# Sort-phase duplicate masks moved from GPSIMD to VectorE with wider rank matmuls, plus a tighter static slot schedule for the second layer

A Trainium2 kernel in raw Bass, reviewed for correctness before it was run.

## The reference

~~~python
import numpy as np
import jax
import jax.numpy as jnp
def _softmax(x, axis=-1):
    return jax.nn.softmax(x, axis=axis)
def _gelu(x):
    return jax.nn.gelu(x, approximate=True)
def _silu(x):
    return jax.nn.silu(x)
def _sigmoid(x):
    return jax.nn.sigmoid(x)
def _layernorm(x, axis=-1, eps=1e-05):
    m = jnp.mean(x, axis=axis, keepdims=True)
    v = jnp.var(x, axis=axis, keepdims=True)
    return (x - m) / jnp.sqrt(v + eps)
def _scatter_add(tgt, idx, src, axis=0):
    return tgt.at[idx].add(src)
def _segment_sum(src, seg, n):
    return jax.ops.segment_sum(src, seg, n)
kernel_name = 'mk_gnn_resnorm_d2_gnn_r8_fe4812'
def setup_inputs(seed: int=0):
    np.random.seed(seed)
    _w = jnp.asarray
    def _rec_inputs():
        import jax
        import jax.numpy as jnp
        _gk = jax.random.key(seed)
        x = -0.0002117 + 1 * jax.random.normal(jax.random.fold_in(_gk, 1), (12500, 256), jnp.float32)
        src = jax.random.randint(jax.random.fold_in(_gk, 2), (200000,), 0, 12500, jnp.int32)
        dst = jax.random.randint(jax.random.fold_in(_gk, 3), (200000,), 0, 12500, jnp.int32)
        _o = jnp.argsort(dst, stable=True)
        src = src[_o]
        dst = dst[_o]
        edge_weight = jax.random.uniform(jax.random.fold_in(_gk, 13), (200000,), jnp.float32, 0.0, 1)
        return (x, src, dst, edge_weight)
    x, src, dst, edge_weight = _rec_inputs()
    def _L0_gnn_setup():
        import jax, jax.numpy as jnp
        import numpy as np
        N = 12500
        E = 200000
        DIN = 256
        DOUT = 128
        H = 4
        DH = DOUT // H
        ORDER = 1
        EPS = 1e-09
        NEG_SLOPE = 0.2
        def _leaky(x):
            return jnp.where(x >= 0, x, NEG_SLOPE * x)
        key = jax.random.key(seed)
        ks = jax.random.split(key, 8)
        feat_in = jax.random.normal(ks[0], (N, DIN), jnp.float32)
        row = jax.random.randint(ks[1], (E,), 0, N)
        col = jax.random.randint(ks[2], (E,), 0, N)
        adj_vals = jax.random.uniform(ks[3], (E,), jnp.float32)
        W = jax.random.normal(ks[4], (ORDER + 1, H, DIN, DH), jnp.float32) * 0.05
        b = jnp.zeros((ORDER + 1, H, DH), jnp.float32)
        att = jax.random.normal(ks[5], (ORDER, H, 2 * DH), jnp.float32) * 0.05
        scale = jnp.ones((ORDER + 1, H, DH), jnp.float32)
        offset = jnp.zeros((ORDER + 1, H, DH), jnp.float32)
        return {'feat_in': feat_in, 'row': row, 'col': col, 'adj_vals': adj_vals, 'W': W, 'b': b, 'att': att, 'scale': scale, 'offset': offset}
    _L0_gnn_all = _L0_gnn_setup()
    _L0_gnn_in = {k: v for k, v in _L0_gnn_all.items() if k in ('W', 'b', 'att', 'scale', 'offset')}
    del _L0_gnn_all
    def _L1_gnn_setup():
        import jax, jax.numpy as jnp
        import numpy as np
        N_NODES = 1250
        N_EDGES = 40000
        IN_DIM = 256
        OUT_DIM = 256
        LN_EPS = 1e-05
        key = jax.random.key(seed)
        ks = jax.random.split(key, 4)
        x = jax.random.normal(ks[0], (N_NODES, IN_DIM), dtype=jnp.float32)
        edge_index = jax.random.randint(ks[1], (2, N_EDGES), 0, N_NODES, dtype=jnp.int64)
        W_msg = jax.random.normal(ks[2], (2 * IN_DIM, OUT_DIM), dtype=jnp.float32) / np.sqrt(2 * IN_DIM)
        b_msg = jnp.zeros((OUT_DIM,), dtype=jnp.float32)
        W_upd = jax.random.normal(ks[3], (IN_DIM + OUT_DIM, OUT_DIM), dtype=jnp.float32) / np.sqrt(IN_DIM + OUT_DIM)
        b_upd = jnp.zeros((OUT_DIM,), dtype=jnp.float32)
        gamma = jnp.ones((OUT_DIM,), dtype=jnp.float32)
        beta = jnp.zeros((OUT_DIM,), dtype=jnp.float32)
        return {'x': x, 'edge_index': edge_index, 'W_msg': W_msg, 'b_msg': b_msg, 'W_upd': W_upd, 'b_upd': b_upd, 'gamma': gamma, 'beta': beta}
    _L1_gnn_all = _L1_gnn_setup()
    _L1_gnn_in = {k: v for k, v in _L1_gnn_all.items() if k in ('W_msg', 'b_msg', 'W_upd', 'b_upd', 'gamma', 'beta')}
    del _L1_gnn_all
    return {'x': x, 'src': src, 'dst': dst, 'edge_weight': edge_weight, 'L0_gnn_W': _L0_gnn_in['W'], 'L0_gnn_b': _L0_gnn_in['b'], 'L0_gnn_att': _L0_gnn_in['att'], 'L0_gnn_scale': _L0_gnn_in['scale'], 'L0_gnn_offset': _L0_gnn_in['offset'], 'L1_gnn_W_msg': _L1_gnn_in['W_msg'], 'L1_gnn_b_msg': _L1_gnn_in['b_msg'], 'L1_gnn_W_upd': _L1_gnn_in['W_upd'], 'L1_gnn_b_upd': _L1_gnn_in['b_upd'], 'L1_gnn_gamma': _L1_gnn_in['gamma'], 'L1_gnn_beta': _L1_gnn_in['beta']}
def reference(x, src, dst, edge_weight, L0_gnn_W, L0_gnn_b, L0_gnn_att, L0_gnn_scale, L0_gnn_offset, L1_gnn_W_msg, L1_gnn_b_msg, L1_gnn_W_upd, L1_gnn_b_upd, L1_gnn_gamma, L1_gnn_beta):
    import jax
    import jax.numpy as jnp
    def _L0_gnn_ref(feat_in, row, col, adj_vals, W, b, att, scale, offset):
        import jax, jax.numpy as jnp
        import numpy as np
        N = 12500
        E = 200000
        DIN = 256
        DOUT = 128
        H = 4
        DH = DOUT // H
        ORDER = 1
        EPS = 1e-09
        NEG_SLOPE = 0.2
        def _leaky(x):
            return jnp.where(x >= 0, x, NEG_SLOPE * x)
        feat = jax.nn.relu(jnp.einsum('nd,ohdk->ohnk', feat_in, W) + b[:, :, None, :])
        feat_self = feat[0]
        feat_nei = feat[1]
        a_self, a_neigh = (att[0, :, :DH], att[0, :, DH:])
        att_s = _leaky(jnp.einsum('hnk,hk->hn', feat_self, a_self))
        att_n = _leaky(jnp.einsum('hnk,hk->hn', feat_nei, a_neigh))
        edge_w = (att_s[:, row] + att_n[:, col]) * adj_vals
        msgs = edge_w[..., None] * feat_nei[:, col, :]
        agg = jax.vmap(lambda m: jax.ops.segment_sum(m, row, num_segments=N))(msgs)
        feat = jnp.stack([feat_self, agg], axis=0)
        mean = feat.mean(axis=-1, keepdims=True)
        var = feat.var(axis=-1, keepdims=True) + EPS
        feat = (feat - mean) * scale[:, :, None, :] * jax.lax.rsqrt(var) + offset[:, :, None, :]
        per_order = feat.transpose(0, 2, 1, 3).reshape(ORDER + 1, N, H * DH)
        feat_out = jnp.concatenate([per_order[o] for o in range(ORDER + 1)], axis=1)
        return feat_out
    def _L1_gnn_ref(x, edge_index, W_msg, b_msg, W_upd, b_upd, gamma, beta):
        import jax, jax.numpy as jnp
        import numpy as np
        N_NODES = 1250
        N_EDGES = 40000
        IN_DIM = 256
        OUT_DIM = 256
        LN_EPS = 1e-05
        row, col = (edge_index[0], edge_index[1])
        msg_in = jnp.concatenate([x[row], x[col]], axis=-1)
        messages = jax.nn.relu(msg_in @ W_msg + b_msg)
        aggregated = jax.ops.segment_sum(messages, col, num_segments=x.shape[0])
        h = jax.nn.relu(jnp.concatenate([x, aggregated], axis=-1) @ W_upd + b_upd)
        mu = jnp.mean(h, axis=-1, keepdims=True)
        var = jnp.mean(jnp.square(h - mu), axis=-1, keepdims=True)
        return (h - mu) * jax.lax.rsqrt(var + LN_EPS) * gamma + beta
    edge_index = jnp.stack([src, dst])
    x = _layernorm(x + _L0_gnn_ref(x, src, dst, edge_weight, L0_gnn_W, L0_gnn_b, L0_gnn_att, L0_gnn_scale, L0_gnn_offset), axis=-1)
    x = _layernorm(x + _L1_gnn_ref(x, edge_index, L1_gnn_W_msg, L1_gnn_b_msg, L1_gnn_W_upd, L1_gnn_b_upd, L1_gnn_gamma, L1_gnn_beta), axis=-1)
    return x
_drawn_inputs = setup_inputs
def setup_inputs(seed=0):
    import zlib
    import numpy as np
    out = dict(_drawn_inputs(seed))
    spreads = {'L0_gnn_b': (0.0, 0.1),
     'L0_gnn_scale': (1.0, 0.2),
     'L0_gnn_offset': (0.0, 0.1),
     'L1_gnn_b_msg': (0.0, 0.1),
     'L1_gnn_b_upd': (0.0, 0.511),
     'L1_gnn_gamma': (1.0, 0.2),
     'L1_gnn_beta': (0.0, 0.1)}
    factors = {}
    for name, (base, spread) in spreads.items():
        noise = np.random.default_rng([zlib.crc32(name.encode()), seed]).standard_normal(out[name].shape)
        drawn = base * np.exp(spread * noise) if base else spread * noise
        out[name] = jnp.asarray(drawn.astype(out[name].dtype))
    for name, factor in factors.items():
        out[name] = (out[name] * factor).astype(out[name].dtype)
    return out
~~~

## The kernel before

This version passed the check below.

Parts that the change does not touch are left out, as marked.

~~~python
import concourse.bass as bass
from concourse import mybir
from contextlib import ExitStack
f32 = mybir.dt.float32
i32 = mybir.dt.int32
bf16 = mybir.dt.bfloat16
f16 = mybir.dt.float16
ALU = mybir.AluOpType
ACT = mybir.ActivationFunctionType
AX = mybir.AxisListType
N = 12500
E = 200000
NT = 98
NP = 49
LASTR = N - 97 * 128
NROW = NT * 128
CH = 1563
CROWS = 1664
NS = 1664
NGT = NS // 4
NG = 407
NC = 13
NH = 7
BL = 3
NB = 108
LANES = 116
COLS = 16
BE = LANES * COLS
NBC = NB * COLS
PC = 15
SLOT = 128 * PC
FW = 132
RW = FW + 2
PIECE = 5
NQ = 4
NPIECE = NQ * 128
MROWS = 210560
NGA = NT * NQ
NPART = 6
SH = COLS - 1 + COLS
LS = 125
LOOK = 3
DEEP = 10
EVS = ((0, 3), (3, 6), (6, 9), (9, 12), (12, 15))
NE = len(EVS)
HALVES = ((0, 9), (9, PC))
C_ID, C_IO, C_LT, C_PID, C_STEP, C_DUMP, C_LIM = 0, 128, 256, 384, 385, 398, 400
C_RK = C_LIM + NB
C_M1 = C_RK + 1
CW = C_M1 + 1
M16, M1, M64 = 201326592.0, 12582912.0, 805306368.0
AW = 12160
A_M = 3
A_ROW = A_M + 2
A_CNT = A_ROW + 4
A_FLAG = A_CNT + 2
A_TILE = A_FLAG + 8 + 14 + 2 + 4 + 1
A_CHUNK = A_TILE + 4
A_LOC = A_CHUNK + 13 + 1
P_TILE, P_NODE, P_DST = 11, 12, 16
S_PREP = P_DST + 1
B_DONE = 4
LAG = 2
I_NP = 3
I_NPT = I_NP + 1
I_PRE = I_NPT + 4
I_D = I_PRE + 2
I_DONE = I_D + 5
T_FLAG = 9
T_DONE = T_FLAG + 1
U_KEYS = {"u0": 4, "u1": 3}
U_EDGE = {"u0": 13, "u1": 12}
U_ROOT = 2 + 16
U_NORM = 7 + U_ROOT
U_X1 = 11 + U_ROOT + U_NORM
U_MID = U_X1 + 2
U_FIN = 5 + 2 * U_NORM
FIRSTS = [(2, c0, min(c0 + 4, NC)) for c0 in range(0, NC, 4)]
TABS = [(kind, c0, min(c0 + 4, NC)) for kind in range(2) for c0 in range(0, NC, 4)]
SHARED = {"b_" + n: ("s_" + m, NB) for n, m in (("hs", "oh"), ("me", "pr"), ("mm", "rk"), ("rc", "L"), ("rv", "F"), ("s2", "lb"), ("sc", "eq"),
                                                ("sq", "or"), ("var", "tot"), ("xc", "ts"), ("z", "L2"), ("y", "l2"))}
SHARED.update({"d_xt" + g: ("a_xt" + g, 16 * (13 if g == "0" else 12)) for g in "012"})
SHARED.update({"f_" + n: ("d_" + m, NP) for n, m in (("oh", "ar"), ("m", "hs"), ("acc", "me"), ("ag", "xc"), ("qe", "rv"),
                                                     ("ot", "s2"), ("re", "sc"), ("sq", "z"))})
SHARED.update({"g_" + n: ("d_" + m, NP) for n, m in (("re", "re"), ("at", "lk"), ("tr", "u"), ("mm", "mm"), ("sq", "sq"), ("add", "x"),
                                                     ("r1", "rc"), ("v1", "var"))})
SHARED.update({"g_gm": ("a_gm", NP)})
SHARED.update({"g_" + n: ("b_" + n, NP) for n in ("rn", "sr", "r2", "v2")})
SHARED.update({"g_" + n: ("b_" + m, 2 * NP) for n, m in (("n1", "nm"), ("b1", "bn"), ("a1", "ag"))})
SHARED.update({f"f_g{g + 4}": (f"e_g{g}", 16 * ((NGA - g + 3) // 4)) for g in range(4)})
SHARED.update({"e_" + n: ("s_" + m, NB) for n, m in (("d", "val"), ("oh", "q"), ("it", "c"), ("mk", "oc"), ("ix", "od"), ("ti", "df"))})
SHARED.update({"u0v": ("s_id", 3 * NB), "u1v": ("s_pt", 2 * NB), "ufv": ("s_cn", NB), "u0g": ("s_fw0", 8 * NB), "u1g": ("s_fw1", 8 * NB)})
SHARED.update({"ump": ("u0p", 2 * 1600), "u1p": ("s_val", NB + NGA), "ufp": ("ip", 3), "umv": ("tb", T_DONE), "u_w": ("u_l", 96)})
SHARED.update({"b_tr": ("a_mm", NP), "b_xt": ("a_hi", NP), "b_x": ("a_lo", NP), "b_xb": ("a_r", NP), "b_pq": ("a_m", NP)})
SHARED.update({"g_qm": ("s_tr", 4 * NB), "g_qc": ("s_sel", 4 * NB), "g_xq": ("tab", 16 * 8)})
def wait(e, sem, v):
    if isinstance(v, int):
        if v > 0:
            e.wait_ge(sem, v)
    else:
        e.wait_ge(sem, v)
def drive(e, total, u, body, head=1, tail=0):
    for j in range(total):
        body(j, j % u, j // u)
def looped(e, total, body, tail=0):
    body(0, 0, 0)
    with e.Fori(1, total - tail) as i:
        body(i, 0, i)
    for j in range(total - tail, total):
        body(j, 0, j)
def owned(g):
    for j in (g // 8 - 1, g // 8):
        if 0 <= j < NP and g - 8 * j < 12:
            yield j, g - 8 * j
LAST_ROW = [33 * (p + 1) + 11 for p in range(NP)]
FIRST_B = [8 * p + 12 for p in range(NP)]
B_STEPS = 22
E_END = FIRST_B[NP - 1] + B_STEPS
FIRST_F = [-(-n // 4) + 3 for n in LAST_ROW]
F_STEPS = 18
F_END = FIRST_F[NP - 1] + F_STEPS
def placed(first, steps, hurry):
    at = {}
    for p in range(NP):
        start, per = hurry.get(p, (steps, 1))
        for o in range(steps):
            g = first[p] + (o if o < start else start + (o - start) // per)
            at.setdefault(g, []).append((p, o))
    return at
AT_B = placed(FIRST_B, B_STEPS, {NP - 5: (14, 2), NP - 4: (8, 2), NP - 3: (0, 2), NP - 2: (0, 3)})
QL = 4
SPAN = 11
AT_F = placed(FIRST_F, F_STEPS, {NP - 4: (8, 2), NP - 3: (0, 2), NP - 2: (0, 3)})
# ... lines 134 to 150 left out
def gnn(nc, x, xT, src, dst, ew, srcB, dstB, ewB, dst0, W0, b0, att, scale, offset, Wm, bm, Wu, bu, gam, bet, cst, out):
    ctx = ExitStack()
    with ctx:
        def sb(name, shape, dt=f32):
            return ctx.enter_context(nc.sbuf_tensor(name, shape, dt))
        sems = {}
        def S(name):
            name = SHARED[name][0] if name in SHARED else name
            if name not in sems:
                sems[name] = ctx.enter_context(nc.semaphore("q_" + name))
# ... lines 161 to 166 left out
        def dram(name, shape, dt=f32):
            return nc.dram_tensor(name, shape, dt).ap()
# ... lines 169 to 206 left out
        A = sb("arena", [128, AW])
# ... lines 208 to 226 left out
        PS = [ctx.enter_context(nc.psum_tensor(f"ps{i}", [128, 512], f32)) for i in range(8)]
# ... lines 228 to 231 left out
        def go(e):
            gate(e, s_gate[e.engine])
        def q4(ap):
            return ap.rearrange("p (a b) -> p a b", a=4)
        def q2(ap):
            return ap.rearrange("p (a b) -> p a b", a=2)
        def b16(v):
            return v.bitcast(bf16)
        def h16(v):
            return v.bitcast(f16)
        def grid(v, n):
            return v.rearrange("p (a b) -> p a b", b=n)
        tabN, tabS, tabK = (grid(tabs[:, k * NGT * 4:(k + 1) * NGT * 4], 4) for k in range(3))
# ... lines 245 to 253 left out
        tileA = take(NBC).bitcast(i32)
        g13, h13 = (v[:, 0:NC * NT].rearrange("p (a b) -> p a b", a=NC) for v in (junk, junk2))
        tfp = grid(h16(take(NBC)), 2)
        tpad = grid(h16(take(NB * SH // 2)), SH)
        iotaH = h16(take(NT // 2))
        iotaB = b16(take(64))
        ngc = b16(take(COLS // 2))
        utb, sel, id16 = (h16(take(64)) for _ in range(3))
        idb = b16(take(64))
        LB = [h16(take(NT // 2)) for _ in range(2)]
        LB2 = [h16(take(NT // 2)) for _ in range(2)]
        TOTS = [h16(take(64)) for _ in range(2)]
        EQ = [grid(h16(take(COLS * (COLS - 1) // 2)), COLS - 1) for _ in range(2)]
        RKP, U2 = (take(COLS) for _ in range(2))
        QD, CD = (grid(b16(take(COLS)), 2) for _ in range(2))
        DD = [grid(b16(take(COLS)), 2) for _ in range(2)]
        TMP = take(COLS)
        CNT = take(NB)
        take = carve(flat, 9856)
        dst_i = take(1600).bitcast(i32)
        gS = take(NC, 128)
        row_i = gS.rearrange("p a b -> p (a b)")[:, 0:1600].bitcast(i32)
        gD = take(NC, 128)
        payp = b16(take(NBC * NPART)).rearrange("p (c a t) -> p c a t", a=NPART, t=2)
        take = carve(flat)
        OHR = [b16(take(COLS * 64)).rearrange("p (c n) -> p c n", n=128) for _ in range(2)]
        VAL = [b16(take(COLS * NPART * COLS // 2)).rearrange("p (c n) -> p c n", n=NPART * COLS) for _ in range(2)]
        OHD = [b16(take(PC * 64)).rearrange("p (c n) -> p c n", n=128)]
        OHC = grid(b16(take(COLS * COLS // 2)), COLS)
        take = carve(flat, 256)
        vt = take(1600)
        NPA, NPC, NPQ, SI = (take(NB) for _ in range(4))
        NPT, DB, HU = (take(NT) for _ in range(3))
        kb, chk = (take(1) for _ in range(2))
        take = carve(tabs[:, :])
        OHS = [grid(h16(take(NT * COLS // 2)), NT) for _ in range(3)]
        PR = [grid(h16(take(NT * COLS // 2)), NT) for _ in range(2)]
        OHD.append(b16(take(PC * 64)).rearrange("p (c n) -> p c n", n=128))
        take = carve(scr[:, :])
        SELT = [b16(take(COLS * 64)).rearrange("p (c n) -> p c n", n=128) for _ in range(2)]
        SPL = [b16(take(3 * FW)).rearrange("p (b n) -> p b n", b=2) for _ in range(3)]
        RS = take(2, FW)
# ... lines 296 to 303 left out
        MK = h16(take(NPIECE // 2))
# ... lines 305 to 318 left out
        WI = take(NB).bitcast(i32)
# ... lines 320 to 324 left out
        TS = [take(2, FW) for _ in range(4)]
        UN = take(2, 128)
        FWN = [b16(take(3 * FW // 2)) for _ in range(2)]
# ... lines 328 to 331 left out
        PT = [take(NPART - 1, COLS) for _ in range(4)]
        MSG = [raw[:, k * PC * RW:(k + 1) * PC * RW].rearrange("p (c w) -> p c w", w=RW) for k in range(2)]
# ... lines 334 to 336 left out
        GB = [take(PIECE, RW) for _ in range(4)]
        US = take(2, 128)
        SQ0 = take(2, 128)
        SW = [take(PIECE, 256) for _ in range(2)]
        take(8320 - 8312)
        X1 = [take(2, 256) for _ in range(2)]
        XN = take(2, 256)
        XT1 = take(4, 128)
        PB = take(2, 256)
# ... lines 346 to 355 left out
        LBC = [b16(take(BL * 256)) for _ in range(2)]
        take = carve(scr[:, 0:4096])
        OT1 = [take(4, 128) for _ in range(2)]
        UH = [take(2, 256) for _ in range(3)]
        AT = take(4, 128)
        XTL = [take(4, 128) for _ in range(2)]
        take = carve(scr[:, 0:4096])
        SW.append(take(PIECE, 256))
        OHW = [take(PIECE, 128) for _ in range(3)]
        IT = [take(128) for _ in range(3)]
        TI = take(NT, NQ).bitcast(i32)
        XR = scr[:, 4096:4608].rearrange("p (a b) -> p a b", a=2)
        XTQ = q4(w0[:, :, :].rearrange("p a b -> p (a b)"))
        def turn(H, ring):
            return ring[H % len(ring)]
        QB = PS[0:3]
        AB = PS[3:7]
        PG = PS[7]
        WU = q4(wm[:, :, :].rearrange("p a b -> p (a b)"))
        WUB = wm[:, :, 0:256]
        GM, BB = attb[:, :], scb[:, :]
# ... lines 377 to 393 left out
        def sb2(p, a, n):
            return small[:, 2 + p % 2, a:a + n]
        def bc2(ap):
            return ap.unsqueeze(1).to_broadcast([128, 2, ap.shape[1]])
        hb = [128, 2, 4, 32]
        def h4(ap):
            return ap.rearrange("p b (h d) -> p b h d", h=4)
        def bh(ap):
            return ap.rearrange("p (b h) -> p b h", b=2)
        def four(rows, j):
# ... lines 404 to 587 left out
        def _(e):
# ... lines 589 to 591 left out
            e.memset(onesb[:, :], 1.0).then_inc(s_pad, 1)
            e.memset(tpad[:, :, 0:COLS - 1], -2.0).then_inc(S("s_tp"), 1)
            for k in range(4):
                e.wait_ge(s_const, 16)
                e.tensor_scalar(i512[:, 128 * k:128 * (k + 1)], iota, 128.0 * k, None, ALU.add).then_inc(S("s_i5"), 1)
            e.wait_ge(s_A, A_ROW)
            e.indirect_dma_start(out=row_i[0:NT + 1, :], out_offset=None, in_=dst.rearrange("(p c) -> p c", p=125),
                                 in_offset=bass.IndirectOffsetOnAxis(ap=ri[0:NT + 1, :], axis=0)).then_inc(S("Ar"), 16)
            e.wait_ge(S("s_prep"), P_TILE)
            e.tensor_copy(tpad[0:LANES, :, COLS - 1:SH], grid(tileA[0:LANES], COLS)).then_inc(S("s_tp"), 1)
            L = slice(0, LANES)
            def sort(j):
                q = j - 8
                if 0 <= q < NB:
# ... lines 606 to 608 left out
                    e.indirect_dma_start(out=FWN[q % 2], out_offset=None, in_=d_ts[0:256 * (k + 1), :],
                                         in_offset=bass.IndirectOffsetOnAxis(ap=WI[:, q:q + 1], axis=0)).then_inc(S(f"s_fw{q % 2}"), 16)
                q = j - 9
                if 0 <= q < NB:
                    waitn(e, "s_pt", 2 * (q + 1))
                    for h in range(2):
                        waitn(e, f"s_st{q % 2}{h}", 16 * (q // 2))
                    P = PT[q % 4]
                    e.tensor_tensor(MSG[q % 2][:, :, FW], P[:, 0, 0:PC], P[:, 1, 0:PC], ALU.add).then_inc(S("s_id"), 1)
                    waitn(e, "s_id", 3 * q)
                    e.tensor_tensor(TMP, P[:, 4, :], P[:, 3, :], ALU.add).then_inc(S("s_id"), 1)
                    waitn(e, "s_id", 3 * q + 2)
                    e.tensor_tensor(MSG[q % 2][:, :, FW + 1], P[:, 2, 0:PC], TMP[:, 0:PC], ALU.add).then_inc(S("s_id"), 1)
                q = j - 2
                if 0 <= q < NB:
                    waitn(e, "s_ts", q + 1)
                    e.tensor_copy(CNT[0:NT, q:q + 1], TOTS[q % 2][0:NT, 0:1]).then_inc(S("s_cn"), 1)
                    e.wait_ge(S("s_tp"), 2)
                    waitn(e, "s_F", q - 1)
                    t = tpad[L, q, :]
                    b15 = [LANES, COLS, COLS - 1]
                    before = bass.AP(tensor=t.tensor, offset=t.offset, ap=[t.ap[0], [1, COLS], [1, COLS - 1]])
                    e.tensor_tensor(EQ[q % 2][L], t[:, COLS - 1:SH].unsqueeze(2).to_broadcast(b15), before, ALU.subtract).then_inc(S("s_df"), 1)
                    waitn(e, "s_df", q + 1)
                    e.tensor_scalar(EQ[q % 2][L], EQ[q % 2][L], 0.0, None, ALU.is_equal).then_inc(S("s_eq"), 1)
                if j == 7:
                    e.wait_ge(s_tab, 16 * 8)
                    e.wait_ge(s_A, A_CHUNK)
                if 0 <= j - 7 < 2 * NC:
                    k, cc = (j - 7) // NC, (j - 7) % NC
                    t, d = ((dstF, gD.bitcast(i32)), (srcF, gS.bitcast(i32)))[k]
                    e.indirect_dma_start(out=d[:, cc, :], out_offset=None, in_=t,
                                         in_offset=bass.IndirectOffsetOnAxis(ap=cI[:, cc:cc + 1], axis=1)).then_inc(S(f"Ag{k}"), 16)
            sorting(sort)
            stored_m(e)
            e.wait_ge(S("s_lz"), 32)
            def gath0(g):
# ... lines 646 to 648 left out
                e.indirect_dma_start(out=GB[g % 4].rearrange("p a b -> p (a b)"), out_offset=None, in_=runs_m,
                                     in_offset=bass.IndirectOffsetOnAxis(ap=TI[:, t, i:i + 1], axis=1)).then_inc(S(f"e_g{g % 4}"), 16)
            for g in range(NGA):
                gath0(g)
# ... lines 653 to 657 left out
            def gath(j, g, i):
                waitn(e, "f_ag", 2 * (j - 7))
                for k in range(4):
                    e.indirect_dma_start(out=G1[j % 8][:, k, :], out_offset=None, in_=d_p,
                                         in_offset=bass.IndirectOffsetOnAxis(ap=tabS[:, j, k:k + 1], axis=0)).then_inc(S(f"f_g{j % 8}"), 16)
            drive(e, NG, 4, gath)
            def slow():
# ... lines 665 to 670 left out
                def clear(j, g, i):
                    for a in (acc0, acc1):
                        e.dma_start(a[bass.ds(j * 128, 128), :], zer[:, :]).then_inc(S("u_z"), 16)
                looped(e, NT + 1, clear)
                e.wait_ge(S("u_z"), 32 * (NT + 1))
                def edges(name, tables, acc):
                    def one(j, g, i):
                        waitn(e, name + "v", j * U_EDGE[name] + U_KEYS[name])
                        go(e)
                        for t, k, o in tables:
                            e.indirect_dma_start(out=o[0:LS, :], out_offset=None, in_=t,
                                                 in_offset=bass.IndirectOffsetOnAxis(ap=k[0:LS, :], axis=0)).then_inc(S(name + "g"), 16)
                        waitn(e, name + "v", j * U_EDGE[name] + U_EDGE[name])
                        go(e)
# ... lines 685 to 689 left out
                def middle(j, g, i):
                    waitn(e, "u_s", 48 * j)
                    waitn(e, "umv", j * U_MID)
                    go(e)
                    e.dma_start(vA, acc0[bass.ds(j * 128, 128), :]).then_inc(S("u_m"), 16)
                    e.dma_start(vX, d_xp[bass.ds(j * 128, 128), :]).then_inc(S("u_m"), 16)
                    waitn(e, "umv", j * U_MID + U_X1)
                    go(e)
                    e.dma_start(d_x1[bass.ds(j * 128, 128), :], vN).then_inc(S("u_s"), 16)
                    waitn(e, "umv", j * U_MID + U_MID)
                    go(e)
                    e.dma_start(d_p[bass.ds(j * 128, 128), :], vPQ[:, 0:256]).then_inc(S("u_s"), 16)
                    e.dma_start(d_q[bass.ds(j * 128, 128), :], vPQ[:, 256:512]).then_inc(S("u_s"), 16)
                looped(e, NT, middle)
                e.wait_ge(S("u_s"), 48 * NT)
# ... lines 705 to 707 left out
                def final(j, g, i):
                    waitn(e, "u_o", 16 * j)
                    waitn(e, "ufv", j * U_FIN)
                    go(e)
                    e.dma_start(vA, acc1[bass.ds(j * 128, 128), :]).then_inc(S("u_m"), 16)
                    e.dma_start(vX, d_x1[bass.ds(j * 128, 128), :]).then_inc(S("u_m"), 16)
                    waitn(e, "ufv", j * U_FIN + U_FIN)
                    go(e)
                    if known(j, lambda j: j == NT - 1):
                        e.dma_start(out[(NT - 1) * 128:N, :], vN[0:LASTR, :]).then_inc(S("u_o"), 16)
                    else:
                        e.dma_start(out[bass.ds(j * 128, 128), :], vN).then_inc(S("u_o"), 16)
                looped(e, NT, final, tail=1)
                e.wait_ge(S("u_o"), 16 * NT)
            unsorted(e, "pool_u", slow)
        @block.scalar
        def _(e):
            def doubled(v):
                return v.unsqueeze(2).to_broadcast([LANES, NBC, 2])
            L = slice(0, LANES)
# ... lines 728 to 732 left out
            def parts(j):
# ... lines 734 to 744 left out
                if j in (38, 42):
                    h = (j - 38) // 4
                    e.wait_ge(s_A, A_LOC)
                    waitn(e, "lc", 16 * h)
                    n = min(NH, NC - h * NH)
                    e.activation(grid(locT[:, 0:n * 128], 128), gD[:, h * NH:h * NH + n, :], ACT.Copy).then_inc(S("lt"), 1)
            def block(n):
                kind, c0, c1 = (TABS + FIRSTS)[n]
# ... lines 753 to 760 left out
            def evict(q, k):
                c0, c1 = EVS[k]
                waitn(e, "s_ex", NE * q + k + 1)
                waitn(e, f"s_st{q % 2}{0 if k < 3 else 1}", 16 * (q // 2))
                e.activation(MSG[q % 2][:, c0:c1, 0:FW], grid(PS[6 + (NE * q + k) % 2][:, 0:(c1 - c0) * FW], FW), ACT.Copy).then_inc(S("s_ev"), 1)
            def upright(q, k):
                waitn(e, "s_tr", 4 * q + k + 1)
# ... lines 768 to 958 left out
        def _(e):
            e.wait_ge(s_pad, 4)
            e.wait_ge(s_A, A_M)
            e.matmul(PS[6][0:NT + 1, 0:1], before[0:125, 0:NT + 1], ones[0:125, 0:1], start=True, stop=True).then_inc(s_Ap, 1)
            e.wait_ge(s_const, 16)
            def totals():
                e.wait_ge(s_A, A_CNT)
                e.matmul(PS[7][:, 0:NT + 1], ones[0:NT + 1, :], diag[0:NT + 1, 0:NT + 1], start=True, stop=True).then_inc(s_Ap, 1)
            def block(n):
                kind, c0, c1 = (TABS + FIRSTS)[n]
                e.wait_ge(s_A, A_LOC + 1)
                wait(e, s_At, n)
                for cc in range(c0, c1):
# ... lines 972 to 981 left out
            L = slice(0, LANES)
# ... lines 983 to 995 left out
            def sort(j):
# ... lines 997 to 1004 left out
                if 0 <= b < NB:
                    waitn(e, "s_lb", b + 1)
                    waitn(e, "s_ts", b - 1)
                    e.matmul(PS[b % 2][0:NT, 128:256], LB[b % 2], sel, start=True, stop=True).then_inc(S("s_tot"), 1)
                if 0 <= x < NB:
                    expand(x, 1)
# ... lines 1011 to 1020 left out
                if 0 <= b < NB:
# ... lines 1022 to 1024 left out
                    e.matmul(v, TOTS[b % 2][0:NT, :], utb[0:NT, 0:NT], start=True, stop=False)
                    e.matmul(v, id16, LB[b % 2], start=False, stop=True).then_inc(S("s_L2"), 1)
                if 0 <= r < NB:
                    turned(r, 2)
# ... lines 1029 to 1032 left out
                    waitn(e, "a_re", k)
                    waitn(e, "s_pt", 2 * (j - 6))
                    waitn(e, f"a_xt{k % 4}", 16 * (k // 4 + 1))
                    for h in range(2):
                        m = half(PS[3][:, 256 + h * 128:256 + (h + 1) * 128], XT0[k % 4], h, 128, 0)
                    m.then_inc(S("a_mm"), 1)
                if 0 <= x < NB:
                    expand(x, 3)
                if 0 <= f < NB:
                    waitn(e, "s_rk", f)
                    waitn(e, "s_eq", f + 1)
                    waitn(e, "s_pr", f + 1)
                    o = grid(PS[2][:, 0:7 * COLS], 7)
                    e.matmul(o, id16[L, :], EQ[f % 2][L, :, 0:7], start=True, stop=False)
                    e.matmul(o, id16[L, :], EQ[f % 2][L, :, 7:14], start=False, stop=False)
                    e.matmul(o[:, :, 0:1], id16[L, :], EQ[f % 2][L, :, 14:15], start=False, stop=False)
                    for k in range(NT // 7):
                        m = e.matmul(o, id16[L, :], PR[f % 2][L, :, 7 * k:7 * k + 7], start=False, stop=(k == NT // 7 - 1))
                    m.then_inc(S("s_F"), 1)
                if 0 <= r < NB:
                    turned(r, 3)
                if 0 <= x < NB:
                    expand(x, 4)
                if 0 <= q < NB:
                    waitn(e, "a_re", min(j + 1 - LAG, NP))
                    waitn(e, "s_pt", 2 * q)
                    waitn(e, "s_val", q + 1)
                    for cc in range(COLS):
                        m = e.matmul(PS[3][:, 0:NPART * COLS], OHR[q % 2][L, cc, :], VAL[q % 2][L, cc, :],
                                     start=(cc == 0), stop=(cc == COLS - 1))
# ... lines 1063 to 1066 left out
            e.wait_ge(s_w, 16 * 6)
            e.wait_ge(S("ix"), I_NP)
            e.matmul(PS[0][0:NB, 0:NT], CNT[0:NT, :], ltri[0:NT, 0:NT], start=True, stop=True)
            e.matmul(PS[0][0:NB, 128:128 + NT], NPC[0:NT, :], ident[0:NT, 0:NT], start=True, stop=True).then_inc(S("ip"), 1)
            e.wait_ge(S("ix"), I_NPT)
            e.matmul(PS[1][0:NB, 0:NT], ltri[0:NB, 0:NB], NPT[0:NB, :], start=True, stop=True).then_inc(S("ip"), 1)
            e.wait_ge(S("ix"), I_D)
            e.matmul(PS[1][0:NB, 128:128 + NT], SI[0:NB, :], DB[0:NB, :], start=True, stop=True).then_inc(S("ip"), 1)
            def index(t):
                waitn(e, "e_mk", t + 1)
# ... lines 1077 to 1083 left out
            e.wait_ge(S("s_ev"), NE * NB)
            e.wait_ge(S("ix"), I_DONE)
            for t in range(LOOK):
                index(t)
            e.wait_ge(S("tb"), T_FLAG)
            e.matmul(PS[6][:, 32:33], ones[0:NB, :], ovs[0:NB, :], start=True, stop=False)
            e.matmul(PS[6][:, 32:33], ones[0:125, :], flag[0:125, :], start=False, stop=True).then_inc(S("tp"), 1)
            e.wait_ge(S("tb"), T_DONE)
            e.wait_ge(S("w2"), 32)
# ... lines 1093 to 1144 left out
            def edge1(j):
                if 2 <= j < NG + 2:
                    waitn(e, "f_re", j - 1)
                    waitn(e, "f_oh", j - 1)
                    for h in range(2):
                        H = 2 * (j - 2) + h
# ... lines 1151 to 1155 left out
                if j < NG:
# ... lines 1157 to 1160 left out
                    for h in range(2):
                        H = 2 * j + h
# ... lines 1163 to 1167 left out
            def node1(p, o):
                if o == 0:
                    waitn(e, "g_re", p)
                    waitn(e, "g_qc", min(p, NP - QL))
                    waitn(e, "f_acc", min(LAST_ROW[p], 4 * NG))
                    for b in range(2):
                        for k in range(2):
# ... lines 1175 to 1239 left out
        def _(e):
# ... lines 1241 to 1250 left out
            L = slice(0, LANES)
# ... lines 1252 to 1265 left out
            e.wait_ge(S("s_b3"), 1)
            e.tensor_tensor(brem, bia, bparts[:, 0], ALU.subtract).then_inc(S("s_b3"), 1)
            e.wait_ge(S("s_b3"), 2)
            e.tensor_copy(bparts[:, 1], brem).then_inc(S("s_b3"), 1)
            e.wait_ge(S("s_b3"), 3)
            e.tensor_tensor(bparts[:, 2], brem, bparts[:, 1], ALU.subtract).then_inc(S("s_b3"), 1)
            e.wait_ge(S("s_dst"), 32)
            A1(e.tensor_copy(first[0:125, :], dst_i[0:125, 0:1]))
# ... lines 1274 to 1284 left out
            def rest(k):
                e.wait_ge(S("s_pc"), (2, 4)[k])
                e.tensor_tensor(wB[L], wB[L], payp[L, :, 3 + k, 0], ALU.subtract).then_inc(S("s_wr"), 1)
            def nodes():
                rest(0)
# ... lines 1290 to 1339 left out
                A1(e.scalar_tensor_tensor(tfl, c[:, C_STEP:C_STEP + NC], 128.0, cS, ALU.mult, ALU.add))
                A1(e.tensor_scalar(cS, tfl, float(E), None, ALU.min))
                A1(e.tensor_scalar(cS, cS, 0.0, None, ALU.max))
                A1(e.tensor_copy(cI, cS))
                assert n[0] == A_CHUNK
            def limits():
                a = bB
                b98 = [128, NC, NT]
                A1(e.tensor_tensor(g13, a[:, 0:NT].unsqueeze(1).to_broadcast(b98),
                                   c[:, C_STEP:C_STEP + NC].unsqueeze(2).to_broadcast(b98), ALU.is_equal))
                A1(e.tensor_reduce(nf[:, 0:NC], g13, AX.X, ALU.max))
                A1(e.tensor_scalar(nf[:, 0:NC], nf[:, 0:NC], -1.0, 1.0, ALU.mult, ALU.add))
                A1(e.tensor_scalar(fsl[:, 0:NT], c[:, C_IO:C_IO + NT], -16.5, -27.5, ALU.mult, ALU.add))
                A1(e.tensor_tensor(fsl[:, 0:NT], fsl[:, 0:NT], a[:, 0:NT], ALU.add))
                A1(e.tensor_tensor(fsl[:, 0:NT], fsl[:, 0:NT], la[:, 0:NT], ALU.add))
                A1(e.tensor_reduce(ovF, fsl[:, 0:NT], AX.X, ALU.max))
                A1(e.tensor_scalar(ovF, ovF, 0.0, None, ALU.is_gt))
                A1(e.tensor_scalar(fsl[:, 0:NT], c[:, C_IO:C_IO + NT], 16.5, -float(SPAN), ALU.mult, ALU.add))
                A1(e.tensor_tensor(fsl[:, 0:NT], fsl[:, 0:NT], a[:, 0:NT], ALU.subtract))
                A1(e.tensor_reduce(ovs, fsl[:, 0:NT], AX.X, ALU.max))
                A1(e.scalar_tensor_tensor(ovF, ovs, 0.0, ovF, ALU.is_gt, ALU.add))
                A1(e.tensor_scalar(tfl, tS, 128.0, None, ALU.mult))
            def edges_in():
                e.wait_ge(S("Ag0"), 16 * NC)
                A1(e.tensor_tensor(gD, gD.bitcast(i32), tfl.unsqueeze(2).to_broadcast([128, NC, 128]), ALU.subtract))
                assert n[0] == A_LOC
                e.wait_ge(S("Ag1"), 16 * NC)
                A1(e.tensor_copy(gS, gS.bitcast(i32)))
            e.wait_ge(S("s_pc"), 1)
            b2 = [LANES, COLS, 2]
            b8 = [LANES, COLS, COLS // 2, 2]
            b49 = [LANES, COLS, NT // 2, 2]
            b64 = [LANES, COLS, 64, 2]
            b6 = [LANES, COLS, NPART, COLS // 2, 2]
            b128 = [128, PC, 64, 2]
            def sort(j):
                if j == 36:
                    edges_in()
                if j == 5:
                    e.wait_ge(S("s_pc"), 7)
                q, w, d, k = j - 5, j - 3, j - 7, j - 1 - LAG
                if 0 <= q < NB:
                    waitn(e, "s_F", q + 1)
                    waitn(e, "s_c", q)
                    e.tensor_reduce(RKP[L], grid(PS[2][L, 0:7 * COLS], 7), AX.X, ALU.add).then_inc(S("s_rk"), 1)
                if j < NB:
                    waitn(e, "s_L", j - 3)
                    waitn(e, "s_pr", j - 3)
                    e.tensor_tensor(twos(OHS[j % 4][L]), iotaH[L, :].rearrange("p (n t) -> p n t", t=2).unsqueeze(1).to_broadcast(b49),
                                    tfp[L, j * COLS:(j + 1) * COLS, :].unsqueeze(2).to_broadcast(b49), ALU.is_equal).then_inc(S("s_oh"), 1)
                if 0 <= q < NB:
                    waitn(e, "s_rk", q + 1)
                    waitn(e, "s_q", q)
                    e.tensor_scalar(U2[L], RKP[L], 1.0 / PC, M1, ALU.mult, ALU.add).then_inc(S("s_v"), 1)
                if 0 <= w < NB:
                    waitn(e, "s_F", w - 1)
                    waitn(e, "s_oh", w + 1)
                    waitn(e, "s_l2", w + 1)
                    e.tensor_tensor(PR[w % 2][L], OHS[w % 4][L], LB2[w % 2][L, :].unsqueeze(1).to_broadcast([LANES, COLS, NT]), ALU.mult)\
                     .then_inc(S("s_pr"), 1)
                if 0 <= d < NB:
                    waitn(e, "s_pt", 2 * d + 1)
                    waitn(e, "s_tr", 4 * (d - 1))
                    e.tensor_tensor(twos(OHD[d % 2]), iotaB.rearrange("p (n t) -> p n t", t=2).unsqueeze(1).to_broadcast(b128),
                                    DD[d % 2][:, 0:PC].unsqueeze(2).to_broadcast(b128), ALU.is_equal).then_inc(S("s_od"), 1)
                if 0 <= q < NB:
                    waitn(e, "s_q", q + 1)
                    waitn(e, "s_oc", q)
                    e.scalar_tensor_tensor(CD[L], QD[L], float(PC), RKP[L].unsqueeze(2).to_broadcast(b2), ALU.mult, ALU.subtract).then_inc(S("s_c"), 1)
                    waitn(e, "s_q", q + 1)
                    waitn(e, "s_pl", q - 1)
                    e.tensor_tensor(twos(OHR[q % 2][L]), iotaB[L, :].rearrange("p (n t) -> p n t", t=2).unsqueeze(1).to_broadcast(b64),
                                    QD[L].unsqueeze(2).to_broadcast(b64), ALU.is_equal).then_inc(S("s_or"), 1)
                if 0 <= k < NP:
                    waitn(e, "a_ar", k)
                    waitn(e, "a_re", k + 1)
                    e.tensor_tensor(UN, TS[k % 4][:, :, 0:128], bc2(attb[:, 128:256]), ALU.mult).then_inc(S("a_u"), 1)
                if 0 <= q < NB:
                    waitn(e, "s_c", q + 1)
                    waitn(e, "s_val", q)
                    e.tensor_tensor(twos(OHC[L]), ngc[L, :].rearrange("p (n t) -> p n t", t=2).unsqueeze(1).to_broadcast(b8),
                                    CD[L].unsqueeze(2).to_broadcast(b8), ALU.is_equal).then_inc(S("s_oc"), 1)
                if 0 <= q < NB:
                    waitn(e, "s_oc", q + 1)
                    e.tensor_tensor(VAL[q % 2][L].rearrange("p c (a n t) -> p c a n t", a=NPART, t=2), twos(OHC[L]).unsqueeze(2).to_broadcast(b6),
                                    payp[L, q * COLS:(q + 1) * COLS].unsqueeze(3).to_broadcast(b6), ALU.mult).then_inc(S("s_val"), 1)
                if 0 <= k < NP:
                    waitn(e, "a_gm", k - 3)
                    waitn(e, "a_u", k + 1)
                    e.tensor_reduce(bh(sm(k, 0, 8)), h4(UN), AX.X, ALU.add).then_inc(S("a_ar"), 1)
                k = j - 2 - LAG
                if 0 <= k < NP:
                    waitn(e, f"a_ts{k % 4}", 16 * (k // 4))
                    waitn(e, "a_ar", k + 1)
                    v = bh(sm(k, 0, 8))
                    e.scalar_tensor_tensor(TS[k % 4][:, :, 128:FW], v, 0.2, v, ALU.mult, ALU.max).then_inc(S("a_gm"), 1)
                k = j - 4 - LAG
                if 0 <= k < NP:
                    waitn(e, "a_m", k + 1)
                    e.tensor_tensor(SPL[k % 3][:, :, 2 * FW:3 * FW], RS, SPL[k % 3][:, :, FW:2 * FW], ALU.subtract).then_inc(S("a_lo"), 1)
                k = j - 3 - LAG
                if 0 <= k < NP:
                    waitn(e, "a_hi", k + 1)
                    waitn(e, "a_lo", k)
                    e.tensor_tensor(RS, TS[k % 4], SPL[k % 3][:, :, 0:FW], ALU.subtract).then_inc(S("a_r"), 1)
                if j == 0:
                    nodes()
# ... lines 1447 to 1456 left out
            def I1(ins):
                m[0] += 1
                ins.then_inc(S("ix"), 1)
                e.wait_ge(S("ix"), m[0])
            B, K = slice(0, NT), slice(0, NB)
            e.wait_ge(S("s_cn"), NB)
# ... lines 1463 to 1506 left out
            D = slice(0, 125)
# ... lines 1508 to 1523 left out
            def ready(g):
# ... lines 1525 to 1528 left out
                e.tensor_tensor(OHW[g % 3], IT[t % 3].unsqueeze(1).to_broadcast(b5), v[:, :, FW].unsqueeze(2).to_broadcast(b5),
                                ALU.is_equal).then_inc(S("e_oh"), 1)
                waitn(e, "e_sw", g + 1)
                e.tensor_tensor(SW[g % 3][:, :, 128:256].rearrange("p s (h d) -> p s h d", h=4),
# ... lines 1533 to 1543 left out
            def own(j, o):
                if o == 2:
                    waitn(e, "d_ar", j)
                    waitn(e, "d_re", j + 1)
                    e.tensor_tensor(US, FS(j), bc2(attb[:, 0:128]), ALU.mult).then_inc(S("d_u"), 1)
                    e.tensor_reduce(bh(so(j, 32, 8)), h4(FS(j)), AX.X, ALU.add).then_inc(S("d_hs"), 1)
                    waitn(e, "d_u", j + 1)
                    e.tensor_reduce(bh(so(j, 0, 8)), h4(US), AX.X, ALU.add).then_inc(S("d_ar"), 1)
                if o == 3:
                    waitn(e, "d_hs", j + 1)
# ... lines 1554 to 1562 left out
                if o == 6:
                    waitn(e, "d_s2", j + 1)
                    e.tensor_reduce(bh(so(j, 48, 8)), h4(SQ0), AX.X, ALU.add).then_inc(S("d_rv"), 1)
                    waitn(e, "d_rv", j + 1)
                    e.tensor_scalar(sm(j % 2, 56, 8), so(j, 48, 8), 1.0 / 32, 1e-9, ALU.mult, ALU.add).then_inc(S("d_var"), 1)
# ... lines 1568 to 1664 left out
            def add(j, ts, k):
                if ts:
                    H = 2 * (j - 3) + k // 2
# ... lines 1668 to 1724 left out
            L = slice(0, LS)
# ... lines 1726 to 1840 left out
_INS = ['x', 'xT', 'src', 'dst', 'edge_weight', 'srcB', 'dstB', 'ewB', 'dst0', 'L0_gnn_W', 'L0_gnn_b', 'L0_gnn_att', 'L0_gnn_scale', 'L0_gnn_offset',
# ... lines 1842 to 1857 left out
def kernel(**inputs):
# ... lines 1859 to 1870 left out
    for name in _INS:
        a = _np.ascontiguousarray(laid[name] if name in laid else inputs[name])
        arrays[f"in_{name}_dram"] = a
        args.append(nc.dram_tensor(f"in_{name}_dram", a.shape, _mybir.dt.from_np(a.dtype), kind="ExternalInput").ap())
    a = constants()
    arrays["in_cst_dram"] = a
    args.append(nc.dram_tensor("in_cst_dram", a.shape, _mybir.dt.from_np(a.dtype), kind="ExternalInput").ap())
    args.append(nc.dram_tensor("out_0_dram", (N, 256), f32, kind="ExternalOutput").ap())
# ... lines 1879 to 1882 left out
~~~

## The change

The change shortens two phases. In the sort, the "same tile earlier in the row" mask `EQ` is made by one VectorE `is_equal` into a ring of four buffers, replacing two GPSIMD instructions. The rank is then accumulated in groups of 14 columns, which halves the TensorE instructions over `PR`.
In the second layer, the static schedule drops from 407 to 403 groups of four slots, and each pair of node tiles may start after `HEAD = 5` rows of slack instead of 11. Two extra instructions in `limits` send graphs that do not fit the shorter schedule to the existing unsorted path.

~~~diff
--- before.py
+++ after.py
@@ -17,9 +17,9 @@
 CH = 1563
 CROWS = 1664
 NS = 1664
 NGT = NS // 4
-NG = 407
+NG = 403
 NC = 13
 NH = 7
 BL = 3
 NB = 108
@@ -55,9 +55,9 @@
 A_CNT = A_ROW + 4
 A_FLAG = A_CNT + 2
 A_TILE = A_FLAG + 8 + 14 + 2 + 4 + 1
 A_CHUNK = A_TILE + 4
-A_LOC = A_CHUNK + 13 + 1
+A_LOC = A_CHUNK + 15 + 1
 P_TILE, P_NODE, P_DST = 11, 12, 16
 S_PREP = P_DST + 1
 B_DONE = 4
 LAG = 2
@@ -87,9 +87,9 @@
 SHARED.update({"g_gm": ("a_gm", NP)})
 SHARED.update({"g_" + n: ("b_" + n, NP) for n in ("rn", "sr", "r2", "v2")})
 SHARED.update({"g_" + n: ("b_" + m, 2 * NP) for n, m in (("n1", "nm"), ("b1", "bn"), ("a1", "ag"))})
 SHARED.update({f"f_g{g + 4}": (f"e_g{g}", 16 * ((NGA - g + 3) // 4)) for g in range(4)})
-SHARED.update({"e_" + n: ("s_" + m, NB) for n, m in (("d", "val"), ("oh", "q"), ("it", "c"), ("mk", "oc"), ("ix", "od"), ("ti", "df"))})
+SHARED.update({"e_" + n: ("s_" + m, NB) for n, m in (("d", "val"), ("oh", "q"), ("it", "c"), ("mk", "oc"), ("ix", "od"))})
 SHARED.update({"u0v": ("s_id", 3 * NB), "u1v": ("s_pt", 2 * NB), "ufv": ("s_cn", NB), "u0g": ("s_fw0", 8 * NB), "u1g": ("s_fw1", 8 * NB)})
 SHARED.update({"ump": ("u0p", 2 * 1600), "u1p": ("s_val", NB + NGA), "ufp": ("ip", 3), "umv": ("tb", T_DONE), "u_w": ("u_l", 96)})
 SHARED.update({"b_tr": ("a_mm", NP), "b_xt": ("a_hi", NP), "b_x": ("a_lo", NP), "b_xb": ("a_r", NP), "b_pq": ("a_m", NP)})
 SHARED.update({"g_qm": ("s_tr", 4 * NB), "g_qc": ("s_sel", 4 * NB), "g_xq": ("tab", 16 * 8)})
@@ -111,9 +111,10 @@
 def owned(g):
     for j in (g // 8 - 1, g // 8):
         if 0 <= j < NP and g - 8 * j < 12:
             yield j, g - 8 * j
-LAST_ROW = [33 * (p + 1) + 11 for p in range(NP)]
+HEAD = 5
+LAST_ROW = [min(33 * (p + 1) + HEAD, 4 * NG) for p in range(NP)]
 FIRST_B = [8 * p + 12 for p in range(NP)]
 B_STEPS = 22
 E_END = FIRST_B[NP - 1] + B_STEPS
 FIRST_F = [-(-n // 4) + 3 for n in LAST_ROW]
@@ -262,9 +263,9 @@
         idb = b16(take(64))
         LB = [h16(take(NT // 2)) for _ in range(2)]
         LB2 = [h16(take(NT // 2)) for _ in range(2)]
         TOTS = [h16(take(64)) for _ in range(2)]
-        EQ = [grid(h16(take(COLS * (COLS - 1) // 2)), COLS - 1) for _ in range(2)]
+        EQ = [grid(h16(take(COLS * (COLS - 1) // 2)), COLS - 1) for _ in range(4)]
         RKP, U2 = (take(COLS) for _ in range(2))
         QD, CD = (grid(b16(take(COLS)), 2) for _ in range(2))
         DD = [grid(b16(take(COLS)), 2) for _ in range(2)]
         TMP = take(COLS)
@@ -622,16 +623,8 @@
                 q = j - 2
                 if 0 <= q < NB:
                     waitn(e, "s_ts", q + 1)
                     e.tensor_copy(CNT[0:NT, q:q + 1], TOTS[q % 2][0:NT, 0:1]).then_inc(S("s_cn"), 1)
-                    e.wait_ge(S("s_tp"), 2)
-                    waitn(e, "s_F", q - 1)
-                    t = tpad[L, q, :]
-                    b15 = [LANES, COLS, COLS - 1]
-                    before = bass.AP(tensor=t.tensor, offset=t.offset, ap=[t.ap[0], [1, COLS], [1, COLS - 1]])
-                    e.tensor_tensor(EQ[q % 2][L], t[:, COLS - 1:SH].unsqueeze(2).to_broadcast(b15), before, ALU.subtract).then_inc(S("s_df"), 1)
-                    waitn(e, "s_df", q + 1)
-                    e.tensor_scalar(EQ[q % 2][L], EQ[q % 2][L], 0.0, None, ALU.is_equal).then_inc(S("s_eq"), 1)
                 if j == 7:
                     e.wait_ge(s_tab, 16 * 8)
                     e.wait_ge(s_A, A_CHUNK)
                 if 0 <= j - 7 < 2 * NC:
@@ -1041,14 +1034,13 @@
                 if 0 <= f < NB:
                     waitn(e, "s_rk", f)
                     waitn(e, "s_eq", f + 1)
                     waitn(e, "s_pr", f + 1)
-                    o = grid(PS[2][:, 0:7 * COLS], 7)
-                    e.matmul(o, id16[L, :], EQ[f % 2][L, :, 0:7], start=True, stop=False)
-                    e.matmul(o, id16[L, :], EQ[f % 2][L, :, 7:14], start=False, stop=False)
-                    e.matmul(o[:, :, 0:1], id16[L, :], EQ[f % 2][L, :, 14:15], start=False, stop=False)
-                    for k in range(NT // 7):
-                        m = e.matmul(o, id16[L, :], PR[f % 2][L, :, 7 * k:7 * k + 7], start=False, stop=(k == NT // 7 - 1))
+                    o = grid(PS[2][:, 0:14 * COLS], 14)
+                    e.matmul(o, id16[L, :], EQ[f % 4][L, :, 0:14], start=True, stop=False)
+                    e.matmul(o[:, :, 0:1], id16[L, :], EQ[f % 4][L, :, 14:15], start=False, stop=False)
+                    for k in range(NT // 14):
+                        m = e.matmul(o, id16[L, :], PR[f % 2][L, :, 14 * k:14 * k + 14], start=False, stop=(k == NT // 14 - 1))
                     m.then_inc(S("s_F"), 1)
                 if 0 <= r < NB:
                     turned(r, 3)
                 if 0 <= x < NB:
@@ -1348,17 +1340,19 @@
                 A1(e.tensor_tensor(g13, a[:, 0:NT].unsqueeze(1).to_broadcast(b98),
                                    c[:, C_STEP:C_STEP + NC].unsqueeze(2).to_broadcast(b98), ALU.is_equal))
                 A1(e.tensor_reduce(nf[:, 0:NC], g13, AX.X, ALU.max))
                 A1(e.tensor_scalar(nf[:, 0:NC], nf[:, 0:NC], -1.0, 1.0, ALU.mult, ALU.add))
-                A1(e.tensor_scalar(fsl[:, 0:NT], c[:, C_IO:C_IO + NT], -16.5, -27.5, ALU.mult, ALU.add))
+                A1(e.tensor_scalar(fsl[:, 0:NT], c[:, C_IO:C_IO + NT], -16.5, -16.5 - HEAD, ALU.mult, ALU.add))
                 A1(e.tensor_tensor(fsl[:, 0:NT], fsl[:, 0:NT], a[:, 0:NT], ALU.add))
                 A1(e.tensor_tensor(fsl[:, 0:NT], fsl[:, 0:NT], la[:, 0:NT], ALU.add))
                 A1(e.tensor_reduce(ovF, fsl[:, 0:NT], AX.X, ALU.max))
                 A1(e.tensor_scalar(ovF, ovF, 0.0, None, ALU.is_gt))
                 A1(e.tensor_scalar(fsl[:, 0:NT], c[:, C_IO:C_IO + NT], 16.5, -float(SPAN), ALU.mult, ALU.add))
                 A1(e.tensor_tensor(fsl[:, 0:NT], fsl[:, 0:NT], a[:, 0:NT], ALU.subtract))
                 A1(e.tensor_reduce(ovs, fsl[:, 0:NT], AX.X, ALU.max))
                 A1(e.scalar_tensor_tensor(ovF, ovs, 0.0, ovF, ALU.is_gt, ALU.add))
+                A1(e.tensor_tensor(ovs, a[:, NT - 1:NT], la[:, NT - 1:NT], ALU.add))
+                A1(e.scalar_tensor_tensor(ovF, ovs, 4.0 * NG, ovF, ALU.is_gt, ALU.add))
                 A1(e.tensor_scalar(tfl, tS, 128.0, None, ALU.mult))
             def edges_in():
                 e.wait_ge(S("Ag0"), 16 * NC)
                 A1(e.tensor_tensor(gD, gD.bitcast(i32), tfl.unsqueeze(2).to_broadcast([128, NC, 128]), ALU.subtract))
@@ -1380,9 +1374,9 @@
                 q, w, d, k = j - 5, j - 3, j - 7, j - 1 - LAG
                 if 0 <= q < NB:
                     waitn(e, "s_F", q + 1)
                     waitn(e, "s_c", q)
-                    e.tensor_reduce(RKP[L], grid(PS[2][L, 0:7 * COLS], 7), AX.X, ALU.add).then_inc(S("s_rk"), 1)
+                    e.tensor_reduce(RKP[L], grid(PS[2][L, 0:14 * COLS], 14), AX.X, ALU.add).then_inc(S("s_rk"), 1)
                 if j < NB:
                     waitn(e, "s_L", j - 3)
                     waitn(e, "s_pr", j - 3)
                     e.tensor_tensor(twos(OHS[j % 4][L]), iotaH[L, :].rearrange("p (n t) -> p n t", t=2).unsqueeze(1).to_broadcast(b49),
@@ -1426,8 +1420,16 @@
                 if 0 <= k < NP:
                     waitn(e, "a_gm", k - 3)
                     waitn(e, "a_u", k + 1)
                     e.tensor_reduce(bh(sm(k, 0, 8)), h4(UN), AX.X, ALU.add).then_inc(S("a_ar"), 1)
+                q = j - 2
+                if 0 <= q < NB:
+                    e.wait_ge(S("s_tp"), 2)
+                    waitn(e, "s_F", q - 3)
+                    t = tpad[L, q, :]
+                    b15 = [LANES, COLS, COLS - 1]
+                    before = bass.AP(tensor=t.tensor, offset=t.offset, ap=[t.ap[0], [1, COLS], [1, COLS - 1]])
+                    e.tensor_tensor(EQ[q % 4][L], t[:, COLS - 1:SH].unsqueeze(2).to_broadcast(b15), before, ALU.is_equal).then_inc(S("s_eq"), 1)
                 k = j - 2 - LAG
                 if 0 <= k < NP:
                     waitn(e, f"a_ts{k % 4}", 16 * (k // 4))
                     waitn(e, "a_ar", k + 1)
~~~

## The check

The check is the build for the chip, then a run in the instruction-level simulator with its race detector on. The run must end, and the outputs must be finite and agree with the reference within bounds. The ways it can end:

A. it passes
B. a data race: two accesses to the same memory (SBUF, PSUM or DRAM) that nothing orders, a PSUM bank conflict among them
C. a semaphore race: a wait that different increments can meet, or an increment or clear that is not ordered with a wait and can change what the wait sees
D. deadlock or hang: instructions wait on each other for ever, whether the build finds the cycle, the simulator stops, or the run times out
E. NaN or inf turns up in an output or on the way
F. wrong values: finite, but they differ from the reference by more than the check allows
G. a read of memory that was never written or still holds another tile's data, or an access out of bounds
H. the build refuses the kernel: no space, an operand or instruction that the hardware rules do not allow, or a check of the builder such as low-precision accumulation
I. the chip stops the program with an error

## The review, before the run

**EQ ring.** VectorE writes `EQ[q % 4]` after `waitn(e, "s_F", q - 3)`. A count of q-3 means F(0) to F(q-4) are done, and block q-4 is the previous holder of that slot. TensorE reads after `waitn(e, "s_eq", f + 1)` and indexes `EQ[f % 4]` in both matmuls. There is one increment per block on an in-order engine, so the total is still NB and the base of `b_sq` (`s_eq`, NB) stays right.

**Cycle check in the sort.** At trip j VectorE first waits for F(j-5).
- That needs EQ(j-5), made at trip j-3.
- It needs PR(j-5), made at trip j-2.
- It needs the reduction of block j-6, made at trip j-1.

All three are earlier in VectorE's own order. F(f) also waits for PR(f), which VectorE issues one trip after EQ(f), so the new producer adds no tighter edge.

**tpad.** GPSIMD writes it twice, each with an increment of `s_tp`. VectorE waits for 2, so both writes have landed. GPSIMD needs only `s_const`, `A_ROW` and `P_TILE` before that point, and its row-index DMA is issued first. VectorE reaches EQ at j=2, after `nodes()` at j=0.

**EQ values.** The old form subtracted and compared with 0. The new form compares small fp16 integers directly, with the pad of -2 matching no tile. The overlapping `before` window is read only. Both SBUF inputs start at partition 0.

**Rank PSUM.** `PS[2][:, 0:14 * COLS]` is 224 fp32 columns, within one bank. The first matmul has start=True and covers all 224, so no later matmul accumulates onto stale data. 7 × 14 = 98 covers `PR`, and column 14 of EQ goes into group 0. The reduction uses the same width, and `s_rk` still guards reuse. Visible sort users of other banks are PS[0], PS[1], PS[3], PS[6] and PS[7]; none uses PS[2].

**Removed GPSIMD waits.** GPSIMD no longer waits on `s_F`. Remaining GPSIMD jobs have their own waits: `s_ts` for CNT, `s_pt`, `s_st` and `s_id` for MSG, and `A_CHUNK` for the `Ag` gathers.

**Semaphores.** `s_df` disappears and `e_ti` becomes its own semaphore with base 0, so the number in use is unchanged. No visible SHARED entry is stacked on `s_df`.

**A counts.** `limits` had 13 A1 calls and now has 15. `A_LOC = A_CHUNK + 15 + 1` matches the assert in `edges_in`. The two new calls come before `tfl`, and each is waited for.

**Schedule limits.** The tile bound is a+la ≤ 16.5(t+1)+5, which for t=2p+1 is exactly 33(p+1)+HEAD. The clamp to 4·NG = 1612 has its own test, `ovs > 4.0 * NG`.

With 97 tiles of about 2048 edges and one of 84 nodes, about 1611.5 slots are expected, with a deviation near 5 if the tiles are taken as independent. The limit is therefore fitted to one graph. If the graph does not fit, the flag selects the slow path, which is correct but long.

**Tail of the F schedule.** FIRST_F for pairs 44 to 48 was 377, 386, 394, 402, 410 and is now 376, 384, 392, 401, 406.
- Pair 47 ends at 406, in the trip where pair 48 starts; the older pair is listed first. Pairs 46 and 47 met the same way before.
- Pair 46 steps 0 and 1 now precede step 17 of pair 44. The steady state, with gaps of 8 and 8, already puts step 0 ahead.
- FIRST_F[48] = NG + 3, after the last edge step.

**Least trusted place.** `EQ` grows by 240 words per partition. RKP through CNT all shift. The takes shown total 6291 words before and 6531 after. The start of that carve is not shown, so an overflow or a hidden overlay at a fixed offset cannot be fully excluded. Code in the omitted lines that still assumes 11 rows of slack is the second worry.

Chances: A 0.65, B 0.07, C 0.03, D 0.07, E 0.01, F 0.05, G 0.03, H 0.08, I 0.01.

Forecast: A

## The result

The version passed the check. It also gave the right result on a Trainium2 chip.

## Which parts matter

Each of these was run through the same check:

- the change without its part at lines 21 to 21 (from `NG = 407`) of the kernel before: failed with a data race ("RaceCondition: Single-core race (core 0) / WRITE(big) without proper synchronization with prior op READ(big) which is PE instruction #19228, but this WRITE is only synchronized with PE instructions through #19221. / Prior Instruction I-69431 :  PE Matmult out=[dt.float32@ps7_set+256:[[512, 128], [1, 128]]] in=[dt.float32@cstb_set:[[510, 128], [1, 128]], dt.float32@big_set+24832:[[25344, 128], [1, 128]]] start_tensor_calc=True stop_tensor_calc=True is_transpose=True tile_size=(128, 128) tile_position=(0, 0) ")
- the change without its part at lines 1384 to 1430 (from `e.tensor_reduce(RKP[L], grid(PS[2][L, 0:7 * COLS], 7), AX.X, ALU.add).`) of the kernel before: deadlocked ("DeadlockException: Deadlock detected! / simulate(): machine quiescent with 9 timeline(s) still parked — deadlock: /   core 0 I-107: parked on SemWait { wait: SyncWait { sync_type: semaphore, id: 128, ant_name: Some("q_a_gm"), wait_mode: sem_ge_imm, wait_value: Some(2), wait_reg: None }, receive_overhead_ns: 0 }")

## Why

**Who makes `EQ` now.** GPSIMD's producer is deleted, so the new VectorE line ending `before, ALU.is_equal).then_inc(S("s_eq"), 1)` is the only visible source of `s_eq`.

The run without the hunk at lines 1384 to 1430 deadlocked. In code order:
- TensorE's `waitn(e, "s_eq", f + 1)` stands before the matmul that ends in `m.then_inc(S("s_F"), 1)`.
- VectorE's `waitn(e, "s_F", q + 1)` stands near the start of trip j=5, with q=0. The `a_gm` increment stands later in the same trip.

With no producer, F(0) never runs and VectorE stops at j=5. The `a_gm` line has k = j - 4, so it has fired once, at j=4. The tool shows a waiter on `q_a_gm` for 2, which fits. That waiter's engine is not shown.

**`EQ` ring of four.** `EQ(q)` is written in trip q+2 after `waitn(e, "s_F", q - 3)`, which covers F(q-4), the last reader of the slot. The reduction earlier in that trip has already waited for F(q-3). F(q-3) needs `EQ`, `PR` and the reduction from trips q-1, q and q+1, all earlier in VectorE's order, so none of these three closes a cycle. With `% 2` slots and the same wait, F(q-2) could still be reading: a race (not run).

**Rank width.** `grid(PS[2][:, 0:14 * COLS], 14)` is 224 fp32 columns. The Trainium skill's page "PSUM — Partial Sum Buffer" gives 512 per bank. The `start=True` matmul covers all 224, column 14 is added at position 0 of each 14, and seven groups of 14 cover the 98 of `PR`. The VectorE reduce must use the same width. A reduce left at 7 would read half the sums in the wrong grouping (not run by itself; in the run above the missing producer deadlocked first).

**`NG`, `HEAD` and the last pair.** `FIRST_F` places a pair's step 0 one trip after the `add` of its last row. For pair 48:
- before: 33·49 + 11 = 1628 = 4·407, so trip 410 = NG + 3;
- after: min(1622, 1612) = 4·403, so trip 406 = NG + 3;
- with `NG = 407` left in: 1622 < 1628, so trip 409 = NG + 2.

`H = 2 * (j - 3) + k // 2` puts the last `add` in trip NG + 2. Only the third version starts the last pair before the edge loop has drained, and it failed with a race. A write to `big` was ordered behind PE instruction #19221, while the transpose #19228 into `ps7` could still be reading `big`. The run shows that `HEAD = 5` with `NG = 407` fails; that the early start is the cause is inferred from the trips.

**Overflow tests.** The tile bound 16.5(t+1) + HEAD reaches 1622 for the last tile, while the schedule holds 1612. The added `scalar_tensor_tensor(ovF, ovs, 4.0 * NG, ovF, ...)` closes that gap. Without it, a graph with 1613 to 1622 rows that met the other limits would be accepted with rows past the last group (not run). The two new A1 calls are counted by `A_CHUNK + 15 + 1` and the assert in `edges_in`.

**Arena.** **Carve.** `EQ` takes 240 more words per partition. The pass shows that the build found room and that no overlap raced or gave wrong values in the checked run.

**Not settled.** The race message does not name the writing instruction or its trip, so which wait fell short is open. Nothing shown says whether the checked graph took the sorted path or the fallback, nor how the other path behaves.

## On a chip

The result states that this version was also right on a Trainium2 chip, for the inputs used there. The Trainium skill's page "VectorE: DVE Perf Modes" describes a hang after a VectorE instruction whose two SBUF inputs start in different quadrants; by the code, the new `is_equal` takes both from `L = slice(0, LANES)` at partition 0 and is not such an instruction. Speed, and graphs that fall on the other side of the overflow tests, are left open: nothing shown covers them.

## The review in hindsight

The forecast was right. The deciding step was the cycle check, which listed the inputs of F(j-5) and found each "earlier in VectorE's own order". The deadlock run fits the chain it relied on: `s_eq` to F, and F to a later trip of VectorE.

It also recomputed `FIRST_F` correctly, but gave one line to "FIRST_F[48] = NG + 3, after the last edge step". The `NG = 407` run suggests that this equality deserved more. It holds before and after the change, and is lost when `HEAD` moves without `NG`.

One suspicion was closed too early. The review found that pair 46's steps 0 and 1 now precede step 17 of pair 44, then answered "already puts step 0 ahead". That covers only step 0. With starts 16 trips apart, step 1 shares a trip with step 17 and is listed after it, so step 1 coming first is new: trip 392 against 393. The argument did not close this; the passing run does so.

The "deviation near 5" for the slot count was given without a derivation. The forecast did not depend on it. The review also named the wrong sharer of `s_eq`: by `SHARED` it is `b_sc`, while `b_sq` is stacked on `s_or`; the count of NB is unaffected.

## What to carry to other kernels

When a static schedule is shortened, recompute the first trip of the last item against the end of the loop that feeds it. Here `NG` and `HEAD` passed together, and keeping the old `NG` gave a race. When a producer moves to another engine, trace its semaphore through the consumer back to the new engine's own waits, trip by trip, because a missing increment there can stop everything. When a PSUM grouping is widened, check the bank limit, the columns covered by the starting matmul and the reader's width together.
